# A change to a kernel

A Trainium2 kernel in raw Bass. Each change is traced through the code before it is run; then its result is given, and at the end why.

## The inputs

The reference program's inputs, by name, type and shape:

~~~text
x: float32 [50000, 96]
src: int32 [50000]
dst: int32 [50000]
edge_attr_32: float32 [50000, 32]
L0_gnn_W: float32 [96, 96]
L0_gnn_b: float32 [96]
L1_gnn_W1_msg: float32 [96, 96]
L1_gnn_W1_edge: float32 [32, 96]
L1_gnn_W1_root: float32 [96, 96]
L1_gnn_b1: float32 [96]
L1_gnn_W2_msg: float32 [96, 96]
L1_gnn_W2_edge: float32 [32, 96]
L1_gnn_W2_root: float32 [96, 96]
L1_gnn_b2: float32 [96]
L2_gnn_W: float32 [96, 96]
L2_gnn_b: float32 [96]
L3_gnn_W: float32 [96, 96]
L3_gnn_att_src: float32 [96]
L3_gnn_att_dst: float32 [96]
L3_gnn_bias: float32 [96]
~~~

## The kernel

This version passes the check below. Parts that the changes do not touch are left out, as marked.

~~~python
import numpy as np
import concourse.bass as bass
from concourse import mybir
from contextlib import ExitStack
F32 = mybir.dt.float32
I32 = mybir.dt.int32
F16 = mybir.dt.float16
ALU = mybir.AluOpType
ACT = mybir.ActivationFunctionType
D = 96
DE = 32
Q = 8
# ... lines 13 to 17 left out
NCH = K // Q
# ... lines 19 to 36 left out
    def sem(self, name):
        self.sems.append(self.enter_context(self.nc.semaphore(name)))
        return self.sems[-1]
# ... lines 40 to 49 left out
def clear(sp, sems):
# ... lines 51 to 53 left out
    for first, last in zip(firsts, lasts):
        sp.sem_clear(range(first, last + 1))
def turn(pe, psum, tile_of, n, ident):
    for q in range(n):
        last = pe.transpose(psum[0:D, q * 128:(q + 1) * 128], tile_of(q), ident[:, :])
    return last
# ... lines 60 to 71 left out
def norm_stats(dve, tile_of, n, st, mv, u, done):
# ... lines 73 to 75 left out
    for q in range(n):
        last = dve.bn_aggr(mv[:, u, q, :], st[:, q, :])
    last.then_inc(done, 1)
# ... lines 79 to 81 left out
def norm_apply(act, tile_of, out_of, rstd, shift, u, n):
    for q in range(n):
        last = act.activation(out_of(q), tile_of(q), ACT.Identity, bias=shift[:, u, q:q + 1],
                              scale=rstd[:, u, q:q + 1])
    return last
def segment_kernel(nc, x, x_t, src_k, dst_ext, dst_before, starts, edge_k, W0, b0, W1m, W1e, W1r, b1, W2m, W2e, W2r, b2,
                   Wg, bg, Wa, att, ba, out):
    ctx = ExitStack()
    with ctx:
        def sb(name, shape, dt=F32):
            return ctx.enter_context(nc.sbuf_tensor(name, shape, dt))
        def sem(name):
            return ctx.enter_context(nc.semaphore(name))
# ... lines 95 to 103 left out
        k.sem = sem
        first, second, third, fourth, fifth = (ctx.enter_context(Stage(nc)) for _ in range(5))
        k.ident = sb("ident", [128, 128])
        k.before = sb("before", [128, 128])
# ... lines 108 to 118 left out
        k.lastok = sb("lastok", [128, K])
# ... lines 120 to 123 left out
        k.through = sb("through", [D, 128])
# ... lines 125 to 129 left out
        numbering(nc, k, first, src_k, dst_ext)
        k.O = sb("O", [128, K + 1, D])
        entry(nc, k, first, x, x_t, dst_before, starts, y0, W0, b0)
        layer0(nc, k, second, first, y0, h0, t1, r1, W1m, W1r, b1)
        first.close()
# ... lines 135 to 142 left out
def numbering(nc, k, stage, src_k, dst_ext):
    EXACT = 3
    ctx = ExitStack()
    with ctx:
        def sb(name, shape, dt=F32):
            return ctx.enter_context(nc.sbuf_tensor("nu_" + name, shape, dt))
        def ps(name):
            return ctx.enter_context(nc.psum_tensor("nu_" + name, [128, 512], F32))
        def sem(name):
            return stage.sem("nu_" + name)
        dcur = sb("dcur", [128, K], I32)
        dnext = sb("dnext", [128, K], I32)
        last = sb("last", [128, K])
# ... lines 156 to 188 left out
        E = sb("E", [128, 2, K])
# ... lines 190 to 234 left out
        def _(dve):
# ... lines 236 to 242 left out
            dve.tensor_scalar(last[:, :], k.next_same[:, :], -1.0, 1.0, ALU.mult, ALU.add)
            dve.drain()
            dve.tensor_tensor_scan(upto[:, :], last[:, :], last[:, :], 0.0, ALU.add, ALU.max)\
               .then_inc(totals, 1)
            dve.drain()
            dve.tensor_tensor(lasts[:, :], upto[:, :], last[:, :], ALU.subtract)
            dve.tensor_copy(lasti[:, :], last[:, :])
# ... lines 250 to 258 left out
            dve.scalar_tensor_tensor(hi[:, :], hi[:, :], 1.0, last[:, :], ALU.add, ALU.mult)
# ... lines 260 to 345 left out
        def _(act):
# ... lines 347 to 356 left out
            act.activation(W[:, 0, K:2 * K], psW1[:, 0:K], ACT.Copy).then_inc(taken, 1)
# ... lines 358 to 379 left out
def entry(nc, k, stage, x, x_t, dst_before, starts, y0, W0, b0):
    RING = 8
    HOT = 4
    NHOT = K // HOT
    ctx = ExitStack()
    with ctx:
        def sb(name, shape, dt=F32):
            return ctx.enter_context(nc.sbuf_tensor("en_" + name, shape, dt))
        def ps(name, banks=1):
            return ctx.enter_context(nc.psum_tensor("en_" + name, [128, banks * 512], F32))
        def sem(name):
            return stage.sem("en_" + name)
# ... lines 392 to 404 left out
        after = sb("after", [128, 128])
# ... lines 406 to 424 left out
        factors = sem("factors")
# ... lines 426 to 467 left out
        def _(dve):
# ... lines 469 to 510 left out
            dve.tensor_tensor(k.lastok[:, :], t[:, 0:K], k.dead[:, :], ALU.subtract)
# ... lines 512 to 555 left out
            dve.reciprocal(inv_out[:, :], inv_out[:, :]).then_inc(factors, 1)
# ... lines 557 to 560 left out
            dve.scalar_tensor_tensor(row[:, :], psA[:, 0:K], 256.0, row[:, :], ALU.mult, ALU.add)\
               .then_inc(factors, 1)
# ... lines 563 to 579 left out
        def _(act):
# ... lines 581 to 591 left out
            act.activation(row[:, :], psB[:, 0:K], ACT.Copy).then_inc(copied_b, 1)
            act.wait_ge(factors, 2)
            for c in range(NCH):
# ... lines 595 to 597 left out
                act.activation(y[:, u, :, ROW], row[:, c * Q:(c + 1) * Q], ACT.Copy)
                act.wait_ge(multiplied, 2 * c + 1)
                for q in range(4):
                    made = act.activation(y[:, u, q, 0:D], psY[0][:, q * 128:q * 128 + D], ACT.Copy,
                                          scale=inv_out[:, c * Q + q:c * Q + q + 1])
                made.then_inc(scaled[0], 1)
        @block.tensor
        def _(pe):
# ... lines 606 to 612 left out
            for c in range(NHOT + 1):
                pe.wait_ge(hot_ready, NHOT + c + 1)
                for q in range(HOT if c < NHOT else 1):
                    first, final = c + q == 0, c == NHOT
                    pe.matmul(psA[:, 0:K], hot_hi[:, c % 2, 0, q, :], hot_lo[:, c % 2, q, :],
                              start=first, stop=final)
                    done = pe.matmul(psB[:, 0:K], hot_hi[:, c % 2, 1, q, :], hot_lo[:, c % 2, q, :],
                                     start=first, stop=final)
# ... lines 621 to 633 left out
def layer0(nc, k, stage, old, y0, hist, t1, r1, Wm, Wr, b):
    SLOTS = 4
    HALF = Q // 2
    ctx = ExitStack()
    with ctx:
        def sb(name, shape, dt=F32):
            return ctx.enter_context(nc.sbuf_tensor("l0_" + name, shape, dt))
        def ps(name, banks):
            return ctx.enter_context(nc.psum_tensor("l0_" + name, [128, banks * 512], F32))
        def sem(name):
            return stage.sem("l0_" + name)
        w = sb("w", [D + 1, 2 * D])
        G = sb("G", [128, SLOTS, Q, YW])
        F = sb("F", [128, 1, YW])
# ... lines 648 to 656 left out
        P = psP[:, :].rearrange("p (q d) -> p q d", q=Q)
        weights = sem("weights")
        gathered = [k.sem(f"l0_gathered{s}") for s in range(SLOTS)]
        kept = [sem(f"kept{s}") for s in range(SLOTS)]
        headed = k.sem("l0_headed")
        ready = sem("ready")
        chained = sem("chained")
# ... lines 664 to 677 left out
        LAST = NCH + 4
        block = ctx.enter_context(nc.Block())
        @block.sync
        def _(sp):
# ... lines 682 to 685 left out
            for t in range(LAST + 1):
                if t < NCH:
                    sp.wait_ge(chained, t + 1)
                    sp.dma_start(rows(hist, t), tile(t)).then_inc(kept[t % SLOTS], 16)
# ... lines 690 to 700 left out
        def _(pool):
            for c in range(NCH):
                s = c % SLOTS
                if c >= SLOTS:
                    pool.wait_ge(joined, c - SLOTS + 1)
                    pool.wait_ge(kept[s], 16 * (c // SLOTS))
# ... lines 707 to 711 left out
            for s in range(SLOTS):
                pool.wait_ge(kept[s], 16 * rounds(NCH, s, SLOTS))
# ... lines 714 to 716 left out
        def _(dve):
            dve.memset(w[D:D + 1, 0:D], 0.0)
            dve.memset(xT[D:D + 1, :], 1.0).then_inc(ready, 1)
            def chain(c):
# ... lines 721 to 732 left out
                done.then_inc(chained, 1)
            def close():
                dve.wait_ge(carried, 1)
                dve.wait_ge(headed, 16)
                dve.tensor_tensor(F[:, 0, 0:ROW], F[:, 0, 0:ROW], psF[:, 0:ROW], ALU.add).then_inc(chained, 1)
            def join(c):
                u, n = c % 2, tiles(c)
                dve.wait_ge(counted, c + 1)
                dve.reciprocal(inv[:, u, 0:n], inv[:, u, 0:n])
                dve.drain()
                if c < NCH:
                    dve.tensor_tensor(inv[:, u, :], inv[:, u, :], k.lastok[:, cols(c)], ALU.mult)
                    dve.drain()
                for q in range(n):
                    at = c * Q + q
                    last = dve.scalar_tensor_tensor(k.O[:, at, :], tile(c)[:, q, 0:D], inv[:, u, q:q + 1],
                                                    k.O[:, at, :], ALU.mult, ALU.add)
                last.then_inc(joined, 1)
                dve.drain()
                norm_stats(dve, lambda q: k.O[:, c * Q + q, :], n, st, mv, u, measured)
            def factors(c):
                u, n = c % 2, tiles(c)
                dve.wait_ge(rooted, c + 1)
                dve.reciprocal(rstd[:, u, 0:n], rstd[:, u, 0:n])
                dve.drain()
                norm_shift(dve, mv, rstd, shift, u, n, factored)
# ... lines 759 to 765 left out
            for t in range(LAST + 1):
# ... lines 767 to 770 left out
                if 2 <= t < NCH + 3:
                    factors(t - 2)
                if 1 <= t < NCH + 2:
                    join(t - 1)
# ... lines 775 to 777 left out
        def _(act):
            def count(c):
                act.wait_ge(chained, c + 1)
                act.activation(inv[:, c % 2, 0:tiles(c)], tile(c)[:, :, COUNT], ACT.Sqrt).then_inc(counted, 1)
            def root(c):
                u, n = c % 2, tiles(c)
                act.wait_ge(measured, c + 1)
                act.activation(rstd[:, u, 0:n], mv[:, u, 0:n, 1], ACT.Sqrt, bias=k.eps[:, :]).then_inc(rooted, 1)
            def apply(c):
                act.wait_ge(factored, c + 1)
                own = lambda q: k.O[:, c * Q + q, :]
                norm_apply(act, own, own, rstd, shift, c % 2, tiles(c)).then_inc(normed, 1)
            def copy(c):
# ... lines 791 to 793 left out
                act.activation(xT[0:D, 0:tiles(c) * 128], psT[0:D, 0:tiles(c) * 128], ACT.Copy).then_inc(copied, 1)
            def take(c):
# ... lines 796 to 799 left out
                act.activation(t_out[:, u, 0:n, :], P[:, 0:n, 0:D], ACT.Copy)
                act.activation(r_out[:, u, 0:n, :], P[:, 0:n, D:2 * D], ACT.Copy).then_inc(taken_lo, 1)
            act.wait_ge(ready, 1)
            for t in range(LAST + 1):
                if 2 <= t < NCH + 3:
                    root(t - 2)
# ... lines 806 to 809 left out
                if 2 <= t < NCH + 3:
                    apply(t - 2)
# ... lines 812 to 814 left out
        def _(pe):
            pe.wait_ge(ready, 1)
            pe.wait_ge(weights, 48)
            def turn_rows(c):
                pe.wait_ge(normed, c + 1)
                if c >= 1:
                    pe.wait_ge(copied, c)
                turn(pe, psT, lambda q: k.O[:, c * Q + q, :], tiles(c), k.ident).then_inc(turned, 1)
            def multiply(c):
                pe.wait_ge(copied, c + 1)
                if c >= 1:
                    pe.wait_ge(taken_lo, c)
                    pe.wait_ge(taken_hi, c)
                for q in range(tiles(c)):
                    last = pe.matmul(P[:, q, 0:2 * D], xT[:, q * 128:(q + 1) * 128], w[:, :], start=True, stop=True)
                last.then_inc(multiplied, 1)
            for t in range(LAST + 1):
                if t == NCH:
                    pe.wait_ge(chained, NCH)
                    pe.matmul(psF[:, 0:ROW], k.carry_from[:, :], tile(NCH - 1)[:, Q - 1, 0:ROW],
                              start=True, stop=True).then_inc(carried, 1)
                if 3 <= t < NCH + 4:
                    multiply(t - 3)
                if 2 <= t < NCH + 3:
                    turn_rows(t - 2)
def layer1(nc, k, stage, old, name, table, root_rows, hist, edge_k, We, to, node):
    first = name == "a"
    SLOTS = 4
    HELD = 3
    ctx = ExitStack()
    with ctx:
        def sb(tag, shape, dt=F32):
            return ctx.enter_context(nc.sbuf_tensor(f"l1{name}_{tag}", shape, dt))
        def ps(tag, banks):
            return ctx.enter_context(nc.psum_tensor(f"l1{name}_{tag}", [128, banks * 512], F32))
        def sem(tag):
            return stage.sem(f"l1{name}_{tag}")
        we = sb("we", [DE, D])
        G = sb("G", [128, SLOTS, Q, D])
        F = sb("F", [128, 1, D])
        R = sb("R", [128, HELD, Q, D])
        edge = sb("edge", [DE, 2, Q // 2 * 128])
        chain_in = sb("chain_in", [D, 128])
        chain_out = sb("chain_out", [D, 129])
        if first:
            w = sb("w", [D + 1, 2 * D])
            xT = sb("xT", [D + 1, Q * 128])
            t_out = sb("t_out", [128, 2, Q, D])
            r_out = sb("r_out", [128, 2, Q, D])
            psT, psP = ps("psT", 2), ps("psP", 4)
            P = psP[:, :].rearrange("p (q d) -> p q d", q=Q)
        else:
            st = sb("st", [128, Q, 6])
            mv = sb("mv", [128, 2, Q, 2])
            lg = sb("lg", [128, 2, Q])
            rstd = sb("rstd", [128, 2, Q])
            shift = sb("shift", [128, 2, Q])
            m = sb("m", [128, Q, D])
            t_out = sb("t_out", [128, 2, Q, 2 * D])
        WAYS = 1 if first else 2
        psE = [ps(f"psE{u}", 2) for u in range(WAYS)]
        E = [half[:, :].rearrange("p (q d) -> p q d", q=Q) for half in psE]
        weights = sem("weights")
        ready = sem("ready")
        gathered = [k.sem(f"l1{name}_gathered{s}") for s in range(SLOTS)]
        kept = [sem(f"kept{s}") for s in range(SLOTS)]
        edge_in = [sem(f"edge_in{u}") for u in range(2)]
        rows_in = [sem(f"rows_in{s}") for s in range(HELD)]
        headed = k.sem(f"l1{name}_headed")
        edged = sem("edged")
        if first:
            added = sem("added")
        chained = sem("chained")
        ends_turned = sem("ends_turned")
        ends_chained = sem("ends_chained")
        carried = sem("carried")
        joined = sem("joined")
        stored = [sem(f"stored{u}") for u in range(2)]
        if first:
            turned, copied, multiplied = sem("turned"), sem("copied"), sem("multiplied")
# ... lines 895 to 903 stand in the diff
            clear(sp, old.sems)
            sp.dma_start(we[:, :], We).then_inc(weights, 16)
            if first:
                Wm, Wr, b = node
                sp.dma_start(w[0:D, 0:D], Wm).then_inc(weights, 16)
                sp.dma_start(w[0:D, D:2 * D], Wr).then_inc(weights, 16)
                sp.dma_start(w[D:D + 1, D:2 * D], b).then_inc(weights, 16)
            def load(c):
                if c < NCH:
                    for h in range(2):
                        if c >= 1:
                            sp.wait_ge(edged, 2 * (c - 1) + h + 1)
                        sp.dma_start(edge[:, h, :], edge_k[c][:, h * 512:(h + 1) * 512]).then_inc(edge_in[h], 16)
                if c >= HELD:
                    sp.wait_ge(turned if first else joined, c - HELD + 1)
                sp.dma_start(R[:, c % HELD, 0:tiles(c), :], rows(root_rows, c)).then_inc(rows_in[c % HELD], 16)
            def store(c):
                u, n = c % 2, tiles(c)
                if first:
                    sp.wait_ge(taken_t, c + 1)
                    sp.dma_start(rows(to[0], c), t_out[:, u, 0:n, :]).then_inc(stored[u], 16)
                    sp.wait_ge(taken_r, c + 1)
                    sp.dma_start(rows(to[1], c), r_out[:, u, 0:n, :]).then_inc(stored[u], 16)
                else:
                    sp.wait_ge(weighted, c + 1)
                    sp.dma_start(rows(to[0], c), t_out[:, u, 0:n, :]).then_inc(stored[u], 16)
            load(0)
            for t in range(LAST + 1):
                if t + 1 <= NCH:
                    load(t + 1)
# ... lines 934 to 941 stand in the diff
        def _(pool):
            for c in range(NCH):
                s = c % SLOTS
                if c >= SLOTS:
                    pool.wait_ge(joined, c - SLOTS + 1)
                    pool.wait_ge(kept[s], 16 * (c // SLOTS))
                for q in range(Q):
                    at = c * Q + q
                    pool.indirect_dma_start(G[:, s, q, :], None, table,
                                            bass.IndirectOffsetOnAxis(k.src[:, at:at + 1], 0))\
                        .then_inc(gathered[s], 16)
            for s in range(SLOTS):
                pool.wait_ge(kept[s], 16 * rounds(NCH, s, SLOTS))
            pool.indirect_dma_start(F[:, 0, :], None, hist, bass.IndirectOffsetOnAxis(k.hrow[:, 0:1], 0))\
                .then_inc(headed, 16)
        @block.vector
        def _(dve):
            if first:
                dve.memset(w[D:D + 1, 0:D], 0.0)
                dve.memset(xT[D:D + 1, :], 1.0)
            dve.memset(chain_out[:, 0:1], 0.0).then_inc(ready, 1)
            def chain(c):
                S = tile(c)
                V = S if first else E[c % WAYS][:, :, 0:D]
                if first:
                    dve.wait_ge(gathered[c % SLOTS], 128 * (c // SLOTS + 1))
                dve.wait_ge(edged, 2 * c + 2)
                if first:
                    dve.tensor_tensor(S, S, E[0][:, :, 0:D], ALU.add).then_inc(added, 1)
                    dve.drain()
                else:
                    if c == 0:
                        dve.tensor_copy(S[:, 0, :], V[:, 0, :])
                    dve.drain()
                for q in range(Q):
                    at = c * Q + q
                    if at:
                        before = S[:, q - 1, :] if q else tile(c - 1)[:, Q - 1, :]
                        done = dve.scalar_tensor_tensor(S[:, q, :], before, k.restart[:, at:at + 1], V[:, q, :],
                                                        ALU.add, ALU.max)
                        if q < Q - 1:
                            dve.drain()
                done.then_inc(chained, 1)
            def close():
                dve.wait_ge(ends_turned, 1)
                dve.tensor_copy(chain_in[:, :], psE[0][0:D, 0:128])
                dve.drain()
                dve.tensor_tensor_scan(chain_out[:, 1:129], k.through[:, :], chain_in[:, :], 0.0, ALU.add, ALU.max)\
                   .then_inc(ends_chained, 1)
                dve.wait_ge(carried, 1)
                dve.wait_ge(headed, 16)
                dve.scalar_tensor_tensor(F[:, 0, :], psE[0][:, 512:512 + D], k.no_carry[:, 0:1], F[:, 0, :],
                                         ALU.add, ALU.max)
                dve.drain()
            def join(c):
# ... lines 997 to 1003 stand in the diff
                                                        R[:, s, q, :], ALU.mult, ALU.add)
                else:
                    last = dve.tensor_tensor(r, F[:, :, :], r, ALU.add)
                dve.drain()
                if first:
                    dve.scalar_tensor_tensor(r, r, LEAK, r, ALU.mult, ALU.max).then_inc(joined, 1)
                else:
                    dve.scalar_tensor_tensor(r, r, LEAK, r, ALU.mult, ALU.max)
                    dve.drain()
                    dve.tensor_tensor(k.O[:, cols(c), :], k.O[:, cols(c), :], r, ALU.add).then_inc(joined, 1)
                    dve.drain()
                    norm_stats(dve, lambda q: k.O[:, c * Q + q, :], n, st, mv, c % 2, measured)
            def factors(c):
                dve.wait_ge(rooted, c + 1)
                norm_shift(dve, mv, rstd, shift, c % 2, tiles(c), factored)
            def weigh(c):
                u, n = c % 2, tiles(c)
                dve.wait_ge(exped, c + 1)
# ... lines 1022 to 1034 stand in the diff
        @block.scalar
        def _(act):
            if not first:
                act.preload_act_table_set("natural_log_exp_and_others")
            act.wait_ge(ready, 1)
            def copy(c):
                act.wait_ge(turned, c + 1)
                if c >= 1:
                    act.wait_ge(multiplied, c)
                act.activation(xT[0:D, 0:tiles(c) * 128], psT[0:D, 0:tiles(c) * 128], ACT.Copy).then_inc(copied, 1)
            def take(c):
                u, n = c % 2, tiles(c)
                act.wait_ge(multiplied, c + 1)
                if c >= 2:
# ... lines 1049 to 1054 stand in the diff
                act.activation(lg[:, u, 0:n], mv[:, u, 0:n, 1], ACT.Ln, bias=k.eps[:, :])
                act.drain()
                act.activation(rstd[:, u, 0:n], lg[:, u, 0:n], ACT.Exp, scale=-0.5).then_inc(rooted, 1)
            def apply(c):
                u, n = c % 2, tiles(c)
                act.wait_ge(factored, c + 1)
                own = lambda q: k.O[:, c * Q + q, :]
                norm_apply(act, own, own, rstd, shift, u, n).then_inc(normed, 1)
                act.drain()
                if c >= 1:
                    act.wait_ge(weighted, c)
                act.activation(m[:, 0:n, :], k.O[:, cols(c), :], ACT.Relu).then_inc(relued, 1)
                act.drain()
                if c >= 2:
                    act.wait_ge(stored[u], 16 * (c // 2))
                act.activation(t_out[:, u, 0:n, 0:D], m[:, 0:n, :], ACT.Exp, bias=k.msg_eps[:, :]).then_inc(exped, 1)
            for t in range(LAST + 1):
                if first:
                    if t >= 3:
# ... lines 1074 to 1082 stand in the diff
            pe.wait_ge(ready, 1)
            def edges(c):
                u, s = c % WAYS, c % SLOTS
                if first:
                    if c >= 1:
                        pe.wait_ge(added, c)
                else:
                    if c >= WAYS:
                        pe.wait_ge(chained, c - WAYS + 1)
                    pe.wait_ge(gathered[s], 128 * (c // SLOTS + 1))
                for h in range(2):
                    half = slice(h * Q // 2, (h + 1) * Q // 2)
                    if not first:
                        pe.matmul(E[u][:, half, 0:D], k.ident[:, :], G[:, s, half, :], start=True, stop=False,
                                  skip_group_check=True)
                    pe.wait_ge(edge_in[h], 16 * (c + 1))
                    for i in range(Q // 2):
                        last = pe.matmul(E[u][:, h * Q // 2 + i, 0:D], edge[:, h, i * 128:(i + 1) * 128], we[:, :],
                                         start=first, stop=True, skip_group_check=not first)
                    last.then_inc(edged, 1)
            def close():
                pe.wait_ge(chained, NCH)
                pe.transpose(psE[0][0:D, 0:128], tile(NCH - 1)[:, Q - 1, :], k.ident[:, :]).then_inc(ends_turned, 1)
                pe.wait_ge(ends_chained, 1)
                pe.transpose(psE[0][:, 512:512 + D], chain_out[:, 0:128], k.ident[0:D, 0:D]).then_inc(carried, 1)
            def turn_rows(c):
                pe.wait_ge(joined, c + 1)
                if c >= 1:
                    pe.wait_ge(copied, c)
                turn(pe, psT, lambda q: R[:, c % HELD, q, :], tiles(c), k.ident).then_inc(turned, 1)
            def multiply(c):
                pe.wait_ge(copied, c + 1)
                if c >= 1:
                    pe.wait_ge(taken_r, c)
                for q in range(tiles(c)):
                    last = pe.matmul(P[:, q, 0:2 * D], xT[:, q * 128:(q + 1) * 128], w[:, :], start=True, stop=True)
                last.then_inc(multiplied, 1)
            edges(0)
            for t in range(LAST + 1):
                if t + 1 < NCH:
                    edges(t + 1)
                if t == NCH:
                    close()
                if first and 2 <= t < NCH + 3:
                    multiply(t - 2)
                if first and 1 <= t < NCH + 2:
                    turn_rows(t - 1)
def layer2(nc, k, stage, old, table, hist, t4, Wg, bg, Wa, att, ba):
    SLOTS = 3
    W2 = 2 * D
    ctx = ExitStack()
    with ctx:
        def sb(name, shape, dt=F32):
            return ctx.enter_context(nc.sbuf_tensor("l2_" + name, shape, dt))
        def ps(name, banks):
            return ctx.enter_context(nc.psum_tensor("l2_" + name, [128, banks * 512], F32))
        def sem(name):
            return stage.sem("l2_" + name)
        wg = sb("wg", [D + 1, D])
        w4 = sb("w4", [D + 1, D + 2])
        waT = sb("waT", [D, D])
        att_in = sb("att_in", [D, 2])
        G = sb("G", [128, SLOTS, Q, W2])
        F = sb("F", [128, 1, W2])
        inv = sb("inv", [128, 2, Q, D])
        vT = sb("vT", [D + 1, Q * 128])
        xT = sb("xT", [D + 1, Q * 128])
        st = sb("st", [128, Q, 6])
        mv = sb("mv", [128, 2, Q, 2])
        lg = sb("lg", [128, 2, Q])
        rstd = sb("rstd", [128, 2, Q])
        shift = sb("shift", [128, 2, Q])
        t_out = sb("t_out", [128, 2, Q, D + 2])
        carry = sb("carry", [128, W2])
        psT, psX, psN, psP = ps("psT", 2), ps("psX", 2), ps("psN", 2), ps("psP", 2)
        N = psN[:, :].rearrange("p (q d) -> p q d", q=Q)
        W4 = D + 2
        PACK = 5
        P0 = psP[:, 0:PACK * W4].rearrange("p (q d) -> p q d", q=PACK)
        P1 = psP[:, 512:512 + (Q - PACK) * W4].rearrange("p (q d) -> p q d", q=Q - PACK)
# ... lines 1163 to 1170 left out
        kept = [sem(f"kept{s}") for s in range(SLOTS)]
        headed = k.sem("l2_headed")
        chained = sem("chained")
# ... lines 1174 to 1192 left out
        LAST = NCH + 6
        block = ctx.enter_context(nc.Block())
        @block.sync
        def _(sp):
# ... lines 1197 to 1203 left out
            for t in range(LAST + 1):
                if t < NCH:
                    sp.wait_ge(chained, t + 1)
                    sp.dma_start(rows(hist, t), tile(t)).then_inc(kept[t % SLOTS], 16)
# ... lines 1208 to 1215 left out
        def _(pool):
            for c in range(NCH):
                s = c % SLOTS
                if c >= SLOTS:
                    pool.wait_ge(joined, c - SLOTS + 1)
                    pool.wait_ge(kept[s], 16 * (c // SLOTS))
# ... lines 1222 to 1226 left out
            for s in range(SLOTS):
                pool.wait_ge(kept[s], 16 * rounds(NCH, s, SLOTS))
# ... lines 1229 to 1231 left out
        def _(dve):
# ... lines 1233 to 1239 left out
            def chain(c):
# ... lines 1241 to 1251 left out
                done.then_inc(chained, 1)
            def close():
# ... lines 1254 to 1257 left out
                dve.tensor_tensor(F[:, 0, :], F[:, 0, :], carry[:, :], ALU.add).then_inc(chained, 1)
            def join(c):
                u, n = c % 2, tiles(c)
                v = inv[:, u, 0:n, :]
                dve.wait_ge(inverted, c + 1)
                dve.tensor_tensor(v, v, tile(c)[:, :, D:W2], ALU.mult)
                dve.drain()
                if c < NCH:
                    for q in range(n):
                        at = c * Q + q
                        last = dve.scalar_tensor_tensor(inv[:, u, q, :], inv[:, u, q, :], k.lastok[:, at:at + 1],
                                                        k.O[:, at, :], ALU.mult, ALU.add)
                else:
                    last = dve.tensor_tensor(v, v, k.O[:, cols(c), :], ALU.add)
                last.then_inc(joined, 1)
# ... lines 1273 to 1278 left out
            def factors(c):
                dve.wait_ge(rooted, c + 1)
                norm_shift(dve, mv, rstd, shift, c % 2, tiles(c), factored)
# ... lines 1282 to 1284 left out
            for t in range(LAST + 1):
                if 4 <= t < NCH + 5:
                    factors(t - 4)
# ... lines 1288 to 1291 left out
                if 1 <= t < NCH + 2:
                    join(t - 1)
# ... lines 1294 to 1298 left out
        def _(act):
            def invert(c):
                u, n = c % 2, tiles(c)
                v = inv[:, u, 0:n, :]
                act.wait_ge(chained, c + 1)
# ... lines 1304 to 1307 left out
                act.activation(v, v, ACT.Exp, scale=-1.0).then_inc(inverted, 1)
            def copy_v(c):
# ... lines 1310 to 1312 left out
                act.activation(vT[0:D, 0:tiles(c) * 128], psT[0:D, 0:tiles(c) * 128], ACT.Copy).then_inc(copied_v, 1)
            def root(c):
                u, n = c % 2, tiles(c)
                act.wait_ge(measured, c + 1)
                act.activation(lg[:, u, 0:n], mv[:, u, 0:n, 1], ACT.Ln, bias=k.eps[:, :])
                act.drain()
                act.activation(rstd[:, u, 0:n], lg[:, u, 0:n], ACT.Exp, scale=-0.5).then_inc(rooted, 1)
            def apply(c):
                act.wait_ge(factored, c + 1)
                own = lambda q: k.O[:, c * Q + q, :]
                norm_apply(act, own, own, rstd, shift, c % 2, tiles(c)).then_inc(normed, 1)
            def copy_x(c):
# ... lines 1325 to 1327 left out
                act.activation(xT[0:D, 0:tiles(c) * 128], psX[0:D, 0:tiles(c) * 128], ACT.Copy).then_inc(copied_x, 1)
            def take(c):
# ... lines 1330 to 1334 left out
                for a, z, P in parts(n):
                    last = act.activation(t_out[:, u, a:z, :], P[:, 0:z - a, :], ACT.Copy)
                last.then_inc(taken, 1)
            act.preload_act_table_set("natural_log_exp_and_others")
            act.wait_ge(ready, 2)
            for t in range(LAST + 1):
# ... lines 1341 to 1346 left out
                if 4 <= t < NCH + 5:
                    apply(t - 4)
                if 3 <= t < NCH + 4:
                    root(t - 3)
# ... lines 1351 to 1353 left out
        def _(pe):
# ... lines 1355 to 1365 left out
            def mix(c):
# ... lines 1367 to 1369 left out
                for q in range(tiles(c)):
                    last = pe.matmul(N[:, q, 0:D], vT[:, q * 128:(q + 1) * 128], wg[:, :], start=True, stop=True)
                last.then_inc(mixed, 1)
# ... lines 1373 to 1377 left out
            def multiply(c):
# ... lines 1379 to 1381 left out
                for a, z, P in parts(tiles(c)):
                    for q in range(a, z):
                        last = pe.matmul(P[:, q - a, :], xT[:, q * 128:(q + 1) * 128], w4[:, :],
                                         start=True, stop=True)
                last.then_inc(multiplied, 1)
            for t in range(LAST + 1):
                if t == NCH:
                    pe.wait_ge(chained, NCH)
# ... lines 1390 to 1401 left out
def layer3(nc, k, stage, t4, hist, out):
    SLOTS = 4
# ... lines 1404 to 1406 left out
    with ctx:
        def sb(name, shape, dt=F32):
            return ctx.enter_context(nc.sbuf_tensor("l3_" + name, shape, dt))
        def ps(name):
            return ctx.enter_context(nc.psum_tensor("l3_" + name, [128, 512], F32))
        def sem(name):
            return stage.sem("l3_" + name)
        G = sb("G", [128, SLOTS, Q, YW])
        F = sb("F", [128, 1, YW])
        H = sb("H", [128, 2, Q, YW])
# ... lines 1417 to 1429 left out
        masked = sb("masked", [128, 128])
# ... lines 1431 to 1441 left out
        kept = [sem(f"kept{s}") for s in range(SLOTS)]
# ... lines 1443 to 1449 left out
        chained = sem("chained")
# ... lines 1451 to 1467 left out
        LAST = NCH + 5
        block = ctx.enter_context(nc.Block())
        @block.sync
        def _(sp):
            for t in range(NCH + 2):
# ... lines 1473 to 1477 left out
                if 0 <= c < NCH:
                    sp.wait_ge(chained, c + 1)
                    sp.dma_start(rows(hist, c), tile(c)).then_inc(kept[c % SLOTS], 16)
        @block.gpsimd
        def _(pool):
            def gather(c):
                s = c % SLOTS
                if c >= SLOTS:
                    pool.wait_ge(joined, c - SLOTS + 1)
                    pool.wait_ge(kept[s], 16 * (c // SLOTS))
# ... lines 1488 to 1492 left out
            def head():
                for s in range(SLOTS):
                    pool.wait_ge(kept[s], 16 * rounds(NCH, s, SLOTS))
# ... lines 1496 to 1505 left out
            for t in range(LAST + 1):
# ... lines 1507 to 1515 left out
        def _(dve):
# ... lines 1517 to 1520 left out
            dve.tensor_tensor(to_score[:, :], k.own[:, 0:K, 1], k.lastok[:, :], ALU.mult)
            dve.tensor_scalar(not_last[:, :], k.lastok[:, :], -1.0, BIG, ALU.add, ALU.mult)
            dve.tensor_scalar(masked[:, :], k.carry_into[:, :], -1.0, BIG, ALU.add, ALU.mult)
# ... lines 1524 to 1560 left out
            def chain(c):
# ... lines 1562 to 1569 left out
                done.then_inc(chained, 1)
            def close_score():
                dve.tensor_scalar(diag[:, :], k.ident[:, :], top[:, K:K + 1], None, ALU.mult).then_inc(diagonal, 1)
                dve.wait_ge(spread_top, 1)
                dve.tensor_tensor(X[:, :], psR[:, 128:256], masked[:, :], ALU.add)
# ... lines 1575 to 1587 left out
            def close():
# ... lines 1589 to 1591 left out
                dve.scalar_tensor_tensor(F[:, 0, 0:W3], F[:, 0, 0:W3], diag[:, 0:1], psF[:, 0:W3],
                                         ALU.mult, ALU.add).then_inc(chained, 1)
                dve.drain()
            def weigh(c):
                u, n = c % 2, tiles(c)
                dve.wait_ge(exped, c + 1)
                dve.tensor_tensor(total[:, 0:n], tile(c)[:, :, SCORE], ex[:, u, 2, 0:n], ALU.mult)
                dve.drain()
                dve.tensor_tensor(total[:, 0:n], total[:, 0:n], ex[:, u, 3, 0:n], ALU.add)
                dve.drain()
                dve.reciprocal(total[:, 0:n], total[:, 0:n])
                dve.drain()
                dve.tensor_tensor(share[:, u, :, 0:n], ex[:, u, 2:4, 0:n],
                                  total[:, 0:n].unsqueeze(1).to_broadcast([128, 2, n]), ALU.mult)\
                   .then_inc(weighed, 1)
            def join(c):
                u, n = c % 2, tiles(c)
                dve.wait_ge(mixed, c + 1)
                for q in range(n):
                    last = dve.scalar_tensor_tensor(e_out[:, c % 3, q, :], tile(c)[:, q, 0:D], share[:, u, 0, q:q + 1],
                                                    e_out[:, c % 3, q, :], ALU.mult, ALU.add)
                last.then_inc(joined, 1)
# ... lines 1614 to 1619 left out
            def factors(c):
                u, n = c % 2, tiles(c)
                dve.wait_ge(rooted, c + 1)
                dve.reciprocal(rstd[:, u, 0:n], rstd[:, u, 0:n])
                dve.drain()
                norm_shift(dve, mv, rstd, shift, u, n, factored)
            for t in range(LAST + 1):
                if t < NCH:
                    score(t)
                if 4 <= t < NCH + 5:
                    factors(t - 4)
                if 1 <= t < NCH + 1:
                    chain(t - 1)
                    weigh(t - 1)
                if t == NCH:
                    close_score()
                if t == NCH + 1:
                    close()
                    weigh(NCH)
                if 3 <= t < NCH + 4:
                    measure(t - 3)
                if 2 <= t < NCH + 3:
                    join(t - 2)
        @block.scalar
        def _(act):
            def exps(c):
# ... lines 1646 to 1651 left out
                for q in range(Q):
                    last = act.activation(tile(c)[:, q, 0:W3], tile(c)[:, q, 0:W3], ACT.Copy,
                                          scale=ex[:, u, 1, q:q + 1])
                last.then_inc(scaled, 1)
# ... lines 1656 to 1663 left out
            def mix(c):
# ... lines 1665 to 1669 left out
                for q in range(n):
                    last = act.activation(e_out[:, c % 3, q, :], H[:, u, q, 0:D], ACT.Copy, scale=share[:, u, 1, q:q + 1])
                last.then_inc(mixed, 1)
# ... lines 1673 to 1676 left out
            def root(c):
                u, n = c % 2, tiles(c)
                act.wait_ge(measured, c + 1)
                act.activation(rstd[:, u, 0:n], mv[:, u, 0:n, 1], ACT.Sqrt, bias=k.eps[:, :]).then_inc(rooted, 1)
            def apply(c):
                u, n = c % 2, tiles(c)
                act.wait_ge(factored, c + 1)
                norm_apply(act, lambda q: e_out[:, c % 3, q, :], lambda q: k.O[:, c * Q + q, :], rstd, shift, u, n)\
                    .then_inc(normed, 1)
            for t in range(LAST + 1):
# ... lines 1687 to 1694 left out
                if 4 <= t < NCH + 5:
                    apply(t - 4)
                if 3 <= t < NCH + 4:
                    root(t - 3)
        @block.tensor
        def _(pe):
# ... lines 1701 to 1707 left out
            pe.wait_ge(chained, NCH)
# ... lines 1709 to 1741 left out
~~~

## The check

Each version is built for the chip and then run in the instruction-level simulator with its race detector on. The run must end, and the outputs must be finite and agree with the reference within bounds. A version can fail by a data race, a semaphore race, a deadlock, NaN or inf, wrong values, a read of memory that it has not written, or a refusal by the build. The simulator fills memory that was never written with NaN and refuses most reads of bytes that still belong to an earlier tile. The race detector takes semaphore waits and drains, with what follows from them, as order. Queue order serves between TensorE's matmuls and transposes, except in the row-tile case below; on another engine it does not order a compute instruction's write after an earlier compute instruction's read, whatever the distance. It also counts as data races, when nothing orders them, two engines on one PSUM bank and 32-partition quadrant, reads included; two matmuls from different row tiles of one tiling mode into one bank and quadrant; and two Pool instructions in which different Q7 cores both read or both write the same 16 partitions, the cores being counted from each operand's start partition. A wait on an engine's compute instruction covers its earlier compute instructions. Most reads of SBUF or PSUM bytes last written under another tensor's name are refused, padding included.

## Change 1, to the kernel above

~~~diff
--- before.py
+++ after.py
@@ -895,9 +895,11 @@
             taken_t, taken_r = sem("taken_t"), sem("taken_r")
         else:
             measured, rooted, factored, normed = sem("measured"), sem("rooted"), sem("factored"), sem("normed")
+            masked = sem("masked")
             relued, exped, weighted = sem("relued"), sem("exped"), sem("weighted")
         tile = lambda c: G[:, c % SLOTS, :, :] if c < NCH else F[:, :, :]
-        LAST = NCH + 3
+        LAG = 1 if first else 2
+        LAST = NCH + LAG + 2
         block = ctx.enter_context(nc.Block())
         @block.sync
         def _(sp):
@@ -934,8 +936,8 @@
                 if t < NCH:
                     sp.wait_ge(chained, t + 1)
                     sp.dma_start(rows(hist, t), tile(t)).then_inc(kept[t % SLOTS], 16)
-                if t >= 3:
-                    store(t - 3)
+                if t >= LAG + 2:
+                    store(t - LAG - 2)
             for u in range(2):
                 sp.wait_ge(stored[u], (32 if first else 16) * rounds(NCH + 1, u, 2))
         @block.gpsimd
@@ -997,7 +999,10 @@
                 n, s = tiles(c), c % HELD
                 r = R[:, s, 0:n, :]
                 dve.wait_ge(rows_in[s], 16 * (c // HELD + 1))
-                if c < NCH:
+                if not first and c < NCH:
+                    dve.wait_ge(masked, c + 1)
+                    dve.tensor_tensor(r, tile(c), r, ALU.add)
+                elif c < NCH:
                     for q in range(n):
                         at = c * Q + q
                         last = dve.scalar_tensor_tensor(R[:, s, q, :], tile(c)[:, q, :], k.lastok[:, at:at + 1],
@@ -1022,13 +1027,15 @@
                 dve.scalar_tensor_tensor(t_out[:, u, 0:n, D:2 * D], m[:, 0:n, :], MSG_EPS, t_out[:, u, 0:n, 0:D],
                                          ALU.add, ALU.mult).then_inc(weighted, 1)
             for t in range(LAST + 1):
+                if not first and 2 <= t < NCH + 3:
+                    join(t - 2)
+                if not first and 3 <= t < NCH + 4:
+                    factors(t - 3)
                 if t < NCH:
                     chain(t)
-                if not first and 2 <= t < NCH + 3:
-                    factors(t - 2)
-                if not first and t >= 3:
-                    weigh(t - 3)
-                if 1 <= t < NCH + 2:
+                if not first and t >= 4:
+                    weigh(t - 4)
+                if first and 1 <= t < NCH + 2:
                     join(t - 1)
                 if t == NCH:
                     close()
@@ -1049,6 +1056,14 @@
                     act.wait_ge(stored[u], 32 * (c // 2))
                 act.activation(t_out[:, u, 0:n, :], P[:, 0:n, 0:D], ACT.Copy).then_inc(taken_t, 1)
                 act.activation(r_out[:, u, 0:n, :], P[:, 0:n, D:2 * D], ACT.Copy).then_inc(taken_r, 1)
+            def mask(c):
+                s = c % SLOTS
+                act.wait_ge(chained, min(c + 2, NCH))
+                act.wait_ge(kept[s], 16 * (c // SLOTS + 1))
+                for q in range(Q):
+                    at = c * Q + q
+                    last = act.activation(tile(c)[:, q, :], tile(c)[:, q, :], ACT.Copy, scale=k.lastok[:, at:at + 1])
+                last.then_inc(masked, 1)
             def root(c):
                 u, n = c % 2, tiles(c)
                 act.wait_ge(measured, c + 1)
@@ -1074,9 +1089,12 @@
                         take(t - 3)
                     if 2 <= t < NCH + 3:
                         copy(t - 2)
-                elif 2 <= t < NCH + 3:
-                    root(t - 2)
-                    apply(t - 2)
+                else:
+                    if 3 <= t < NCH + 4:
+                        root(t - 3)
+                        apply(t - 3)
+                    if 1 <= t < NCH + 1:
+                        mask(t - 1)
         @block.tensor
         def _(pe):
             pe.wait_ge(weights, 64 if first else 16)
~~~

### Trace

1. The hunks, all in `layer1`.
- New semaphore `masked` (second pass only); `LAG` = 1 or 2; `LAST` = NCH+3 (first) or NCH+4.
- SP: `store(t - LAG - 2)`; touches `weighted`, `stored`, `t_out`.
- DVE `join`: for `not first and c < NCH`, waits `masked`, then one `tensor_tensor(r, tile(c), r)` on G and R.
- DVE loop: second pass becomes join(t-2), factors(t-3), chain(t), weigh(t-4), close; first pass keeps chain(t), join(t-1), close.
- ACT: new `mask(c)`, scales G slot c%4 in place by `k.lastok`, waits `chained`, `kept[s]`, increments `masked`.
- ACT loop: root/apply at t-3, mask at t-1.

2. First pass. LAG = 1 gives LAST = NCH+3 and store(t-3), the old values. `join` takes the `elif`, the old code. The DVE order is chain(t), join(t-1), close, as before. Nothing moves there; the rest concerns the second pass.

3. Loop ranges. join: t = 2..NCH+2 gives c = 0..NCH. factors, root, apply: t = 3..NCH+3 gives 0..NCH. weigh and store: t = 4..NCH+4 gives 0..NCH. mask: t = 1..NCH gives 0..NCH-1, so `masked` reaches NCH, and the largest wait is `masked >= NCH` at c = NCH-1. `close()` at t = NCH precedes join(NCH) at t = NCH+2, with its `dve.drain()` after the write of F. All counts match.

4. Who reads tile(c) before mask(c) overwrites it? chain(c) writes it; chain(c+1) reads `tile(c - 1)[:, Q - 1, :]` at q = 0; SP's DMA reads it into `hist`; PE's identity matmul in edges(c) reads `G[:, s, half, :]`; PE's `close` reads `tile(NCH - 1)[:, Q - 1, :]`.
- chain(c+1): mask(c) waits `chained >= c+2`, posted by the last instruction of chain(c+1); by the check's rule that covers its earlier ones. For c = NCH-1 there is no later chain, and `chained >= NCH` covers chain(NCH-1).
- SP's DMA: `kept[s] >= 16*(c//4+1)`. c = 0: 16; c = 5: slot 1, 32. The next increment on the slot is DMA c+4, behind chain(c+4), gather c+4, `joined >= c+1`, join(c) and `masked >= c+1`. Only DMA c can meet the value, so no semaphore race arises.
- edges(c): increments `edged` on its last matmul; the Trainium skill, PSUM — Partial Sum Buffer, states that matmuls start and complete in program order. chain(c) waits `edged >= 2c+2`, and mask(c) waits on chain(c).

5. The remaining reader: `pe.transpose(psE[0][0:D, 0:128], tile(NCH - 1)[:, Q - 1, :], ...).then_inc(ends_turned, 1)`, behind `pe.wait_ge(chained, NCH)`. mask(NCH-1) writes the same bytes at q = Q-1. Is the write ordered after this read?
- Its own waits: `chained >= min(NCH+1, NCH)` = NCH, the same event that releases the transpose, and `kept`, whose DMA also follows only `chained >= NCH` plus SP's earlier waits.
- ACT's earlier waits: mask(NCH-1) is issued at t = NCH, after root(NCH-3) and apply(NCH-3). root waits on `measured` from join(NCH-3), DVE t = NCH-1; the unchanged wait line stands in the diff. apply waits `factored >= NCH-2` from factors(NCH-3), DVE t = NCH, and `weighted >= NCH-3` from weigh(NCH-4), also DVE t = NCH.
- DVE at t = NCH runs join(NCH-2), factors(NCH-3), weigh(NCH-4), then `close()`. The wait `dve.wait_ge(ends_turned, 1)` stands inside `close()`, after both increments, so neither carries the transpose.
- `act.wait_ge(stored[u], 16 * (c // 2))` for c = NCH-3 is store(NCH-5), issued at SP t = NCH-1 after `weighted >= NCH-4`, DVE t = NCH-1. It too lies before `close()`.
- SP before the DMA of t = NCH-1: load(NCH) waits `joined >= NCH-2`, join(NCH-3); earlier `edged` waits reach only matmuls issued before the transpose.
In the second pass `close` does not increment `chained`, and ACT waits on neither `ends_turned` nor `carried`. A PE read and an ACT write of G slot (NCH-1)%4, column Q-1, are unordered. The old code only read that tile after chain(NCH-1). In time the transpose probably runs first, since mask also waits for a DMA and for apply; the pair is unordered on every schedule all the same.

6. Does a deadlock stop the run before that point? Trips of the second pass:
- DVE t=0 chain(0), t=1 chain(1). ACT t=1 mask(0) needs `chained >= 2` and DMA 0: both come.
- DVE t=2: join(0) needs `masked >= 1`, given. chain(2) needs edges(2): `chained >= 1`, gather 2, load(2) issued at SP t=1. Free.
- SP t=2: load(3) issues its edge DMAs, then waits `joined >= 1`, join(0) at DVE t=2, before chain(2). Then `chained >= 3`. Free.
- DVE t=3: join(1) needs mask(1), ACT t=2, `chained >= 3` and DMA 1. factors(0) needs root(0), ACT t=3, needing join(0). chain(3) follows.
- ACT t=3: apply(0) needs factors(0); mask(2) needs chain(3) and DMA 2. DVE t=4: join(2), factors(1), chain(4), weigh(0). chain(4) needs gather 4: `joined >= 1`, `kept[0] >= 16`.
- ACT t=4: apply(1) needs weigh(0), behind chain(4), which depends on no ACT work of t=4 other than root(1). mask(3) needs chain(4).
- SP t: load(t+1) needs join(t-2), DMA t needs chain(t), store(t-4) needs weigh(t-4), all DVE trip t. join(t-2) needs mask(t-2), whose DMA left at SP t-2. apply(c) needs store(c-2), SP t = c+2, before ACT t = c+3.
- End: `close` needs `headed`, behind the last `kept`; join(NCH-1) at t = NCH+1 needs mask(NCH-1). No cycle appears.

7. Two-deep buffers under the longer lag. `mv[u]` of c is written by join(c) at DVE t = c+2. join(c+2) rewrites it at t = c+4, after factors(c) at t = c+3 waited `rooted >= c+1`; factors(c+1) opens no conflict, being the other half. factors(c) reads `mv[u]` on DVE, and join(c+2) drains before `norm_stats`. `shift[u]` rewritten by factors(c+2) at t = c+5 follows weigh(c)'s `exped >= c+1` at t = c+4. `rstd[u]` rewritten by root(c+2) follows apply(c)'s drains. The body of `norm_shift` is left out.

8. Slot reuse and new operands. Gather c+4 waits `joined >= c+1`, which follows `masked >= c+1`, so mask's write is covered. R slot reuse keeps `joined >= c-2`; join(c) waits `rows_in`. The new `tensor_tensor` is followed by the existing `dve.drain()`. mask's eight activations touch disjoint columns; an fp32 `[128,1]` scale with `ACT.Copy` is an ordinary pointer operand, and `k.lastok` is written in `entry`. The Trainium skill, ScalarE: Activation LUTs, says copy is in every table set. The values equal tile·lastok + r, as before.

9. Weighing. Counts, slots and progress close. The one fault is step 5: mask(NCH-1) writes `tile(NCH - 1)[:, Q - 1, :]` with no wait path from PE's transpose in `close`. It is reached because the run does not stall earlier. Wrong values would follow only if the mask won the race, so the race report ranks first. The forecast is a data race in the second `layer1` pass at its last chunk.

Verdict before the run: it fails with a data race (chance of passing: 5 in 100).

### Result

The version failed with a data race.

~~~text
RaceCondition: Single-core race (core 0)
WRITE(l1b_G) without proper synchronization with prior op READ(l1b_G) which is PE instruction #4425, but this WRITE is only synchronized with PE instructions through #4424.
Prior Instruction I-26036 :  PE Matmult wait:S[l1b_chained]>=49 out=[dt.float32@l1b_psE0_set:[[1024, 96], [1, 128]]] in=[dt.float32@ident_set:[[128, 128], [1, 128]], dt.float32@l1b_G_set+672:[[3072, 128], [1, 96]]] start_tensor_calc=True stop_tensor_calc=True is_transpose=True tile_size=(128, 128) tile_position=(0, 0)  update:S[l1b_ends_turned]++1
Current Instruction I-25296 : ACT Activation out=[dt.float32@l1b_G_set+672:[[3072, 128], [1, 96]]] in=[dt.float32@l1b_G_set+672:[[3072, 128], [1, 96]], 0, dt.float32@lastok_set+391:[[392, 128], [1, 1]], 0] func=ActivationFunctionType.Copy  update:S[l1b_masked]++1
~~~

## Trying a fix

Step 5 found this fault. PE #4425 is the `close` transpose behind `l1b_chained>=49`, NCH = 49. Offset 672 is slot 0, column 7, and `lastok` 391 is the last column: mask(48). ACT's order ends at #4424, so that mask must wait for `ends_turned`.

~~~diff
--- before.py
+++ after.py
@@ -1061,4 +1061,6 @@
                 act.wait_ge(chained, min(c + 2, NCH))
                 act.wait_ge(kept[s], 16 * (c // SLOTS + 1))
+                if c == NCH - 1:
+                    act.wait_ge(ends_turned, 1)
                 for q in range(Q):
                     at = c * Q + q
~~~

The transpose itself posts `ends_turned`, once, so the count of 1 orders ACT's last mask after PE's read. PE reaches it needing only `chained >= NCH` and its earlier matmuls, none of which waits on mask(NCH-1), so no cycle arises. The other readers of the tile are already covered. No memory is added. The remaining risk is a second fault in the longer lag or in left-out lines such as `norm_shift`. Chance of passing: 91 in 100.

The patched version passed the check.

The pass confirms that the missing wait was the whole reported fault and that the wait brings no deadlock in the simulator; the patched version was not run on a chip. The patch cures the fault. Only column Q-1 needs the order, so it gives up the overlap of the transpose with the scaling of the other seven columns. The wait could stand just before the activation with `q == Q - 1` instead (not run).

## Why change 1 failed

The check takes only semaphore waits and drains as order between a read on one engine and a write on another. Before the change nothing wrote this tile after its `chain`, since `join` only read it. The hazard holds on a chip too (not run): the Trainium skill, Trainium Architecture — The Big Picture, says that engines synchronize only through semaphores, and an early mask would have PE transpose scaled values.

The trace in hindsight. Step 5 decided it, and it holds: it named both accesses and showed that no wait of ACT follows `ends_turned`.

Step 7 rested on the left-out body of `norm_shift`. Step 8 placed the writing of `k.lastok` in `entry` from one printed line among left-out ones. Step 5's remark that the transpose "probably runs first" was a guess about timing.

The patched version passed. In the simulator this bears out the absence of deadlock (step 6), the reuse of `mv`, `shift` and `rstd` (step 7), and the operands and values (step 8). No second fault showed.

To carry over. When a change adds a compute write to a tile, list every earlier reader on every engine, including one-off code such as `close`, and find what orders each before the write: a path of waits or, on the writing engine itself, a drain. Check the last trip separately where a wait value is clamped, as in `min(c + 2, NCH)`.
